# Probability spread in the second-batch attention units: block stores issued from the Activation queue, one completion semaphore per store, and a reordered Activation schedule

A Trainium2 kernel in raw Bass, reviewed for correctness before it was run.

## The reference

~~~python
import numpy as np
import jax
import jax.numpy as jnp
def _softmax(x, axis=-1):
    return jax.nn.softmax(x, axis=axis)
def _gelu(x):
    return jax.nn.gelu(x, approximate=True)
def _silu(x):
    return jax.nn.silu(x)
def _sigmoid(x):
    return jax.nn.sigmoid(x)
def _layernorm(x, axis=-1, eps=1e-05):
    m = jnp.mean(x, axis=axis, keepdims=True)
    v = jnp.var(x, axis=axis, keepdims=True)
    return (x - m) / jnp.sqrt(v + eps)
def _scatter_add(tgt, idx, src, axis=0):
    return tgt.at[idx].add(src)
def _segment_sum(src, seg, n):
    return jax.ops.segment_sum(src, seg, n)
kernel_name = 'mk_perceiver_d1_seqx_r4_6521ad'
def setup_inputs(seed: int=0):
    np.random.seed(seed)
    _w = jnp.asarray
    def _rec_inputs():
        import jax
        import jax.numpy as jnp
        _rk = jax.random.key(seed)
        x = -0.0005146 + 1 * jax.random.normal(jax.random.fold_in(_rk, 1), (2, 64, 256), jnp.float32)
        _lenS = 64 - jax.random.randint(jax.random.fold_in(_rk, 7), (2,), 0, max(1, 64 // 4) + 1, jnp.int32)
        _lenS2 = 1024 - jax.random.randint(jax.random.fold_in(_rk, 8), (2,), 0, max(1, 1024 // 4) + 1, jnp.int32)
        _ctx_1024P = jax.random.normal(jax.random.fold_in(_rk, 11), (2, 16, 256), jnp.float32)
        _ctx_1024c = jax.random.dirichlet(jax.random.fold_in(_rk, 511), 0.3 * jnp.ones((16,), jnp.float32), (2, 1024))
        _ctx_1024t = jnp.einsum('bsk,bkd->bsd', _ctx_1024c, _ctx_1024P)
        _ctx_1024t = _ctx_1024t * jax.lax.rsqrt(jnp.mean(jnp.square(_ctx_1024t)) + 1e-12) * 0.953939
        ctx_1024 = -0.000392918 + 0.999932 * (_ctx_1024t + 0.3 * jax.random.normal(jax.random.fold_in(_rk, 611), (2, 1024, 256), jnp.float32))
        _validS = jnp.arange(64)[None, :] < _lenS[:, None]
        _validS2 = jnp.arange(1024)[None, :] < _lenS2[:, None]
        _causal = jnp.tril(jnp.ones((64, 64), dtype=bool))
        mask_BxS2_bf1 = jnp.ones((2, 1024), dtype=bool)
        return (x, ctx_1024, mask_BxS2_bf1)
    x, ctx_1024, mask_BxS2_bf1 = _rec_inputs()
    def _L0_xattn_setup():
        import jax, jax.numpy as jnp
        import numpy as np
        DIM = 256
        DIM_LATENT = 256
        DIM_HEAD = 64
        HEADS = 16
        INNER = HEADS * DIM_HEAD
        def layernorm(x, g, b, eps=1e-05):
            m = jnp.mean(x, axis=-1, keepdims=True)
            v = jnp.mean((x - m) ** 2, axis=-1, keepdims=True)
            return (x - m) / jnp.sqrt(v + eps) * g + b
        def rmsnorm(x, gamma, eps=1e-08):
            n = jnp.linalg.norm(x, axis=-1, keepdims=True) * x.shape[-1] ** (-0.5)
            return x / jnp.maximum(n, eps) * gamma
        key = jax.random.key(seed)
        ks = jax.random.split(key, 8)
        b, n, m = (4, 1024, 128)
        x = jax.random.normal(ks[0], (b, n, DIM), dtype=jnp.float32)
        latents = jax.random.normal(ks[1], (b, m, DIM_LATENT), dtype=jnp.float32)
        mask = jnp.ones((b, n), dtype=bool)
        s = 0.02
        return {'x': x, 'latents': latents, 'mask': mask, 'ln_x_g': jnp.ones((DIM,), jnp.float32), 'ln_x_b': jnp.zeros((DIM,), jnp.float32), 'ln_l_g': jnp.ones((DIM_LATENT,), jnp.float32), 'ln_l_b': jnp.zeros((DIM_LATENT,), jnp.float32), 'qn_g': jnp.ones((DIM_HEAD,), jnp.float32), 'kn_g': jnp.ones((DIM_HEAD,), jnp.float32), 'Wq': jax.random.normal(ks[2], (DIM_LATENT, INNER), jnp.float32) * s, 'Wkv': jax.random.normal(ks[3], (DIM, 2 * INNER), jnp.float32) * s, 'Wout': jax.random.normal(ks[4], (INNER, DIM_LATENT), jnp.float32) * s, 'bout': jnp.zeros((DIM_LATENT,), jnp.float32)}
    _L0_xattn_all = _L0_xattn_setup()
    _L0_xattn_in = {k: v for k, v in _L0_xattn_all.items() if k in ('ln_x_g', 'ln_x_b', 'ln_l_g', 'ln_l_b', 'qn_g', 'kn_g', 'Wq', 'Wkv', 'Wout', 'bout')}
    del _L0_xattn_all
    def _L0_attn_setup():
        import jax, jax.numpy as jnp
        import numpy as np
        SEQ, BATCH, HIDDEN = (512, 2, 256)
        NUM_HEADS, HEAD_DIM = (16, 64)
        LN_EPS = 1e-06
        NEG_INF = -10000000000.0
        key = jax.random.key(seed)
        k1, k2, k3 = jax.random.split(key, 3)
        inputs_q = jax.random.normal(k1, (SEQ, BATCH, HIDDEN), dtype=jnp.float32)
        ln_scale = jnp.ones((HIDDEN,), dtype=jnp.float32)
        ln_bias = jnp.zeros((HIDDEN,), dtype=jnp.float32)
        qkv_kernel = jax.random.normal(k2, (HIDDEN, 3, NUM_HEADS * HEAD_DIM), dtype=jnp.float32) / np.sqrt(HIDDEN).astype(np.float32)
        out_kernel = jax.random.normal(k3, (NUM_HEADS * HEAD_DIM, HIDDEN), dtype=jnp.float32) / np.sqrt(NUM_HEADS * HEAD_DIM).astype(np.float32)
        return {'inputs_q': inputs_q, 'ln_scale': ln_scale, 'ln_bias': ln_bias, 'qkv_kernel': qkv_kernel, 'out_kernel': out_kernel}
    _L0_attn_all = _L0_attn_setup()
    _L0_attn_in = {k: v for k, v in _L0_attn_all.items() if k in ('ln_scale', 'ln_bias', 'qkv_kernel', 'out_kernel')}
    del _L0_attn_all
    def _L0_ffn_setup():
        import jax, jax.numpy as jnp
        import numpy as np
        LN_EPS = 1e-05
        def entmax15(z):
            z = z / 2.0
            z = z - jnp.max(z, axis=-1, keepdims=True)
            zs = -jnp.sort(-z, axis=-1)
            k = jnp.arange(1, z.shape[-1] + 1, dtype=z.dtype)
            mean = jnp.cumsum(zs, axis=-1) / k
            meansq = jnp.cumsum(zs * zs, axis=-1) / k
            ss = k * (meansq - jnp.square(mean))
            delta = (1.0 - ss) / k
            tau = mean - jnp.sqrt(jnp.clip(delta, 0.0))
            support = jnp.sum((tau <= zs).astype(jnp.int32), axis=-1, keepdims=True)
            tau_star = jnp.take_along_axis(tau, support - 1, axis=-1)
            return jnp.square(jnp.clip(z - tau_star, 0.0))
        def layernorm_noaffine(v):
            m = jnp.mean(v, axis=-1, keepdims=True)
            var = jnp.mean(jnp.square(v - m), axis=-1, keepdims=True)
            return (v - m) / jnp.sqrt(var + LN_EPS)
        def cp_mumoe(x, gate, Win, Wout):
            ones = jnp.ones(x.shape[:-1] + (1,), x.dtype)
            xb = jnp.concatenate([x, ones], axis=-1)
            z = jnp.einsum('btd,dr->btr', xb, Win) * gate
            return jnp.einsum('btr,or->bto', z, Wout)
        key = jax.random.key(seed)
        ks = jax.random.split(key, 8)
        B, T, D, O, D2, E, R = (8, 512, 256, 1024, 256, 16, 128)
        s = lambda k, shape, scale: jax.random.normal(k, shape, jnp.float32) * scale
        return {'x': s(ks[0], (B, T, D), 1.0), 'proj': s(ks[1], (D, E), D ** (-0.5)), 'C1': s(ks[2], (E, R), E ** (-0.5)), 'Win1': s(ks[3], (D + 1, R), D ** (-0.5)), 'Wout1': s(ks[4], (O, R), R ** (-0.5)), 'C2': s(ks[5], (E, R), E ** (-0.5)), 'Win2': s(ks[6], (O + 1, R), O ** (-0.5)), 'Wout2': s(ks[7], (D2, R), R ** (-0.5))}
    _L0_ffn_all = _L0_ffn_setup()
    _L0_ffn_in = {k: v for k, v in _L0_ffn_all.items() if k in ('proj', 'C1', 'Win1', 'Wout1', 'C2', 'Win2', 'Wout2')}
    del _L0_ffn_all
    return {'x': x, 'ctx_1024': ctx_1024, 'mask_BxS2_bf1': mask_BxS2_bf1, 'L0_xattn_ln_x_g': _L0_xattn_in['ln_x_g'], 'L0_xattn_ln_x_b': _L0_xattn_in['ln_x_b'], 'L0_xattn_ln_l_g': _L0_xattn_in['ln_l_g'], 'L0_xattn_ln_l_b': _L0_xattn_in['ln_l_b'], 'L0_xattn_qn_g': _L0_xattn_in['qn_g'], 'L0_xattn_kn_g': _L0_xattn_in['kn_g'], 'L0_xattn_Wq': _L0_xattn_in['Wq'], 'L0_xattn_Wkv': _L0_xattn_in['Wkv'], 'L0_xattn_Wout': _L0_xattn_in['Wout'], 'L0_xattn_bout': _L0_xattn_in['bout'], 'L0_attn_ln_scale': _L0_attn_in['ln_scale'], 'L0_attn_ln_bias': _L0_attn_in['ln_bias'], 'L0_attn_qkv_kernel': _L0_attn_in['qkv_kernel'], 'L0_attn_out_kernel': _L0_attn_in['out_kernel'], 'L0_ffn_proj': _L0_ffn_in['proj'], 'L0_ffn_C1': _L0_ffn_in['C1'], 'L0_ffn_Win1': _L0_ffn_in['Win1'], 'L0_ffn_Wout1': _L0_ffn_in['Wout1'], 'L0_ffn_C2': _L0_ffn_in['C2'], 'L0_ffn_Win2': _L0_ffn_in['Win2'], 'L0_ffn_Wout2': _L0_ffn_in['Wout2']}
def reference(x, ctx_1024, mask_BxS2_bf1, L0_xattn_ln_x_g, L0_xattn_ln_x_b, L0_xattn_ln_l_g, L0_xattn_ln_l_b, L0_xattn_qn_g, L0_xattn_kn_g, L0_xattn_Wq, L0_xattn_Wkv, L0_xattn_Wout, L0_xattn_bout, L0_attn_ln_scale, L0_attn_ln_bias, L0_attn_qkv_kernel, L0_attn_out_kernel, L0_ffn_proj, L0_ffn_C1, L0_ffn_Win1, L0_ffn_Wout1, L0_ffn_C2, L0_ffn_Win2, L0_ffn_Wout2):
    import jax
    import jax.numpy as jnp
    def _L0_xattn_ref(x, latents, mask, ln_x_g, ln_x_b, ln_l_g, ln_l_b, qn_g, kn_g, Wq, Wkv, Wout, bout):
        import jax, jax.numpy as jnp
        import numpy as np
        DIM = 256
        DIM_LATENT = 256
        DIM_HEAD = 64
        HEADS = 16
        INNER = HEADS * DIM_HEAD
        def layernorm(x, g, b, eps=1e-05):
            m = jnp.mean(x, axis=-1, keepdims=True)
            v = jnp.mean((x - m) ** 2, axis=-1, keepdims=True)
            return (x - m) / jnp.sqrt(v + eps) * g + b
        def rmsnorm(x, gamma, eps=1e-08):
            n = jnp.linalg.norm(x, axis=-1, keepdims=True) * x.shape[-1] ** (-0.5)
            return x / jnp.maximum(n, eps) * gamma
        b, n, _ = x.shape
        m = latents.shape[1]
        h, d = (HEADS, DIM_HEAD)
        scale = d ** (-0.5)
        xn = layernorm(x, ln_x_g, ln_x_b)
        ln = layernorm(latents, ln_l_g, ln_l_b)
        q = (ln @ Wq).reshape(b, m, h, d).transpose(0, 2, 1, 3)
        kv = jnp.concatenate([xn @ Wkv, ln @ Wkv], axis=1)
        kv = kv.reshape(b, n + m, 2, h, d)
        k = kv[:, :, 0].transpose(0, 2, 1, 3)
        v = kv[:, :, 1].transpose(0, 2, 1, 3)
        qn = rmsnorm(q, qn_g) * scale
        kn = rmsnorm(k, kn_g)
        sim = jnp.einsum('bhid,bhjd->bhij', qn, kn)
        max_neg = -jnp.finfo(sim.dtype).max
        padded_mask = jnp.concatenate([mask, jnp.ones((b, m), bool)], axis=1)
        sim = jnp.where(padded_mask[:, None, None, :], sim, max_neg)
        attn = jax.nn.softmax(sim.astype(jnp.float32), axis=-1).astype(sim.dtype)
        out = jnp.einsum('bhij,bhjd->bhid', attn, v)
        out = out.transpose(0, 2, 1, 3).reshape(b, m, h * d)
        return out @ Wout + bout
    def _L0_attn_ref(inputs_q, ln_scale, ln_bias, qkv_kernel, out_kernel):
        import jax, jax.numpy as jnp
        import numpy as np
        SEQ, BATCH, HIDDEN = (512, 2, 256)
        NUM_HEADS, HEAD_DIM = (16, 64)
        LN_EPS = 1e-06
        NEG_INF = -10000000000.0
        s, b, h = inputs_q.shape
        mu = jnp.mean(inputs_q, axis=-1, keepdims=True)
        var = jnp.mean(jnp.square(inputs_q - mu), axis=-1, keepdims=True)
        ln_out = (inputs_q - mu) * jax.lax.rsqrt(var + LN_EPS) * ln_scale + ln_bias
        qkv = jnp.einsum('sbh,htk->stbk', ln_out, qkv_kernel)
        q = qkv[:, 0].reshape(s, b, NUM_HEADS, HEAD_DIM)
        k = qkv[:, 1].reshape(s, b, NUM_HEADS, HEAD_DIM)
        v = qkv[:, 2].reshape(s, b, NUM_HEADS, HEAD_DIM)
        scale = 1.0 / np.sqrt(HEAD_DIM).astype(np.float32)
        logits = jnp.einsum('qbhd,kbhd->bhqk', q, k) * scale
        causal = jnp.tril(jnp.ones((s, s), dtype=bool))
        logits = jnp.where(causal[None, None], logits, jnp.asarray(NEG_INF, logits.dtype))
        attn = jax.nn.softmax(logits, axis=-1)
        ctx = jnp.einsum('bhqk,kbhd->qbhd', attn, v).reshape(s, b, NUM_HEADS * HEAD_DIM)
        return jnp.einsum('sbk,kh->sbh', ctx, out_kernel)
    def _L0_ffn_ref(x, proj, C1, Win1, Wout1, C2, Win2, Wout2):
        import jax, jax.numpy as jnp
        import numpy as np
        LN_EPS = 1e-05
        def entmax15(z):
            z = z / 2.0
            z = z - jnp.max(z, axis=-1, keepdims=True)
            zs = -jnp.sort(-z, axis=-1)
            k = jnp.arange(1, z.shape[-1] + 1, dtype=z.dtype)
            mean = jnp.cumsum(zs, axis=-1) / k
            meansq = jnp.cumsum(zs * zs, axis=-1) / k
            ss = k * (meansq - jnp.square(mean))
            delta = (1.0 - ss) / k
            tau = mean - jnp.sqrt(jnp.clip(delta, 0.0))
            support = jnp.sum((tau <= zs).astype(jnp.int32), axis=-1, keepdims=True)
            tau_star = jnp.take_along_axis(tau, support - 1, axis=-1)
            return jnp.square(jnp.clip(z - tau_star, 0.0))
        def layernorm_noaffine(v):
            m = jnp.mean(v, axis=-1, keepdims=True)
            var = jnp.mean(jnp.square(v - m), axis=-1, keepdims=True)
            return (v - m) / jnp.sqrt(var + LN_EPS)
        def cp_mumoe(x, gate, Win, Wout):
            ones = jnp.ones(x.shape[:-1] + (1,), x.dtype)
            xb = jnp.concatenate([x, ones], axis=-1)
            z = jnp.einsum('btd,dr->btr', xb, Win) * gate
            return jnp.einsum('btr,or->bto', z, Wout)
        a = entmax15(layernorm_noaffine(jnp.einsum('btd,de->bte', x, proj)))
        g1 = jnp.einsum('bte,er->btr', a, C1)
        h = cp_mumoe(x, g1, Win1, Wout1)
        h = jax.nn.gelu(h, approximate=False)
        g2 = jnp.einsum('bte,er->btr', a, C2)
        return cp_mumoe(h, g2, Win2, Wout2)
    x = x + _L0_xattn_ref(ctx_1024, _layernorm(x, axis=-1), mask_BxS2_bf1, L0_xattn_ln_x_g, L0_xattn_ln_x_b, L0_xattn_ln_l_g, L0_xattn_ln_l_b, L0_xattn_qn_g, L0_xattn_kn_g, L0_xattn_Wq, L0_xattn_Wkv, L0_xattn_Wout, L0_xattn_bout)
    x = x + _L0_attn_ref(_layernorm(x, axis=-1), L0_attn_ln_scale, L0_attn_ln_bias, L0_attn_qkv_kernel, L0_attn_out_kernel)
    x = x + _L0_ffn_ref(_layernorm(x, axis=-1), L0_ffn_proj, L0_ffn_C1, L0_ffn_Win1, L0_ffn_Wout1, L0_ffn_C2, L0_ffn_Win2, L0_ffn_Wout2)
    return x
_drawn_inputs = setup_inputs
def setup_inputs(seed=0):
    import zlib
    import numpy as np
    out = dict(_drawn_inputs(seed))
    spreads = {'L0_xattn_ln_x_g': (1.0, 0.6),
     'L0_xattn_ln_x_b': (0.0, 0.379),
     'L0_xattn_ln_l_g': (1.0, 0.6),
     'L0_xattn_ln_l_b': (0.0, 0.8),
     'L0_xattn_qn_g': (1.0, 0.6),
     'L0_xattn_kn_g': (1.0, 0.6),
     'L0_xattn_bout': (0.0, 0.1),
     'L0_attn_ln_scale': (1.0, 0.2),
     'L0_attn_ln_bias': (0.0, 0.1)}
    factors = {'L0_ffn_proj': 5.316,
     'L0_ffn_C1': 5.294,
     'L0_ffn_Win1': 5.576,
     'L0_ffn_Wout1': 5.562,
     'L0_ffn_C2': 4.936,
     'L0_ffn_Win2': 4.996,
     'L0_ffn_Wout2': 5.228}
    for name, (base, spread) in spreads.items():
        noise = np.random.default_rng([zlib.crc32(name.encode()), seed]).standard_normal(out[name].shape)
        drawn = base * np.exp(spread * noise) if base else spread * noise
        out[name] = jnp.asarray(drawn.astype(out[name].dtype))
    for name, factor in factors.items():
        out[name] = (out[name] * factor).astype(out[name].dtype)
    return out
~~~

## The kernel before

This version passed the check below.

Parts that the change does not touch are left out, as marked.

~~~python
import math
from contextlib import ExitStack
import concourse.bass as bass
from concourse import mybir
F32 = mybir.dt.float32
F32R = mybir.dt.float32r
BF16 = mybir.dt.bfloat16
ACT = mybir.ActivationFunctionType
ALU = mybir.AluOpType
AX = mybir.AxisListType
P = 128
BIG = 3.0e38
def perceiver_layer(nc, x, ctx, mask, ln_x_g, ln_x_b, ln_l_g, ln_l_b, qn_g, kn_g, Wq, Wkv, Wout, bout,
                    ln_scale, ln_bias, qkv_kernel, out_kernel, proj, C1, Win1, Wout1, C2, Win2, Wout2, out):
    B, M, D = x.shape
    J = ctx.shape[1]
    INNER = Wq.shape[1]
    DH = qn_g.shape[0]
    H = INNER // DH
    DC = D // P
    G = H // 2
    NT = J // P
    KW = J + M
    NB = NT + 1
    TILES = B * NT + 1
    UNITS = B * G
    FA = B * NT // 2
    QI = 2
    LT = 4
    ITEMS_A = FA + 2
    ITEMS = TILES + 1
    BLOCKED = range(ITEMS_A + 1, ITEMS - 2)
    QD = P // 4
    SPREAD = G + 2
    R = C1.shape[1]
    E = proj.shape[1]
    O = Wout1.shape[0]
    OC = O // P
# ... lines 39 to 47 left out
    with ExitStack() as stack:
        def sb(name, shape, dt=F32):
            return stack.enter_context(nc.sbuf_tensor(name, shape, dt))
        def sem(name):
            return stack.enter_context(nc.semaphore(name))
        def shared(first, then):
            with nc.sbuf_tensor(*first) as a:
# ... lines 55 to 156 left out
        p_spread = nc.dram_tensor("p_spread", [UNITS - SPREAD, P, J], F32, kind="Internal").ap()
        p_blocks = [xnh_room[:, 0:NT // 2, :].rearrange("p k d -> p (k d)"),
                    xnl_room[:, NT // 2:NT, :].rearrange("p k d -> p (k d)")]
        p_back = [xnh_room[:, NT // 2:NT, :].rearrange("p k d -> p (k d)"),
                  xnl_room[:, 0:NT // 2, :].rearrange("p k d -> p (k d)")]
        def pt_count(u, c):
            return 3 * u + c + 1 if u < SPREAD else 3 * SPREAD + u - SPREAD + 1
        def split_count(u, c):
            return 3 * u + c + 1 if u < SPREAD else 3 * SPREAD + 2 * (u - SPREAD) + (2 if c == 2 else 1)
        def spread_blocks(ap):
            return ap.rearrange("p (i c r) -> p c i r", i=4, r=QD)
        def probs_rows(ap):
            return ap[:, 0:NT, :].rearrange("p c (i r) -> p c i r", i=4)
        spread = nc.dram_tensor("spread", [len(BLOCKED), P, J], F32, kind="Internal").ap()
# ... lines 171 to 180 left out
        banks = stack.enter_context(nc.psum_tensor("banks", [P, 8, 512], F32))
# ... lines 182 to 186 left out
        w_bout = sem("w_bout")
        w_gain = sem("w_gain")
        w_mask = sem("w_mask")
        ones_ready = sem("ones_ready")
        lat_sd = sem("lat_sd")
        w_cols = sem("w_cols")
        cols_ps = sem("cols_ps")
        cols_ready = sem("cols_ready")
        x0T_ready = sem("x0T_ready")
        z1_ready = sem("z1_ready")
        w_ctx = [sem(f"w_ctx{s}") for s in range(4)]
        w_lat = sem("w_lat")
        consts = sem("consts")
        same_ready = sem("same_ready")
        zeroed = sem("zeroed")
        lat_mv = sem("lat_mv")
        eps_ready = sem("eps_ready")
        lat_hat = sem("lat_hat")
        ln_ready = sem("ln_ready")
        lnh_ready = sem("lnh_ready")
        lns_ready = sem("lns_ready")
        dchain = sem("dchain")
        pchain = sem("pchain")
        wk_hi = sem("wk_hi")
        wk_hi_dve = sem("wk_hi_dve")
        wk_lo = sem("wk_lo")
        mask_ready = sem("mask_ready")
        mv_ready = sem("mv_ready")
        rstd_ready = sem("rstd_ready")
        xhat_ready = sem("xhat_ready")
        xhat_act = sem("xhat_act")
        xg_ready = sem("xg_ready")
        xn_ready = sem("xn_ready")
        xnh_ready = sem("xnh_ready")
        xnl_ready = sem("xnl_ready")
        xt_ps = sem("xt_ps")
        xth_ready = sem("xth_ready")
        xtl_ready = sem("xtl_ready")
        lnT_ready = sem("lnT_ready")
        k_ps = sem("k_ps")
        sq_ready = sem("sq_ready")
        n2_ready = sem("n2_ready")
        sd_ready = sem("sd_ready")
        rnp_ready = sem("rnp_ready")
        kn_ready = sem("kn_ready")
        kt_ps = sem("kt_ps")
        kt_ready = sem("kt_ready")
        kb_ready = sem("kb_ready")
        kb_stored = sem("kb_stored")
        kq_landed = sem("kq_landed")
        pb_ready = sem("pb_ready")
        mh_ps = sem("mh_ps")
        pb_stored = sem("pb_stored")
        pq_landed = [sem("pq_landed0"), sem("pq_landed1")]
        qg_ready = sem("qg_ready")
        qbd_ready = sem("qbd_ready")
        s_ps = sem("s_ps")
        kh_ready = sem("kh_ready")
        kl_ready = sem("kl_ready")
        max_ready = sem("max_ready")
        exp_ready = sem("exp_ready")
        twice_ready = sem("twice_ready")
        rinv_ready = sem("rinv_ready")
        pt_ps = sem("pt_ps")
        pth_ready = sem("pth_ready")
        ptl_ready = sem("ptl_ready")
        u_ps = sem("u_ps")
        un_ready = sem("un_ready")
        ut_ps = sem("ut_ps")
        ut_ready = sem("ut_ready")
        o_ps = sem("o_ps")
        o_ready = sem("o_ready")
        w_tail = {k: sem("w_" + k) for k in ("qkv", "outk", "wout", "rows2", "ffn_a", "ffn_b", "c", "bias")}
        xb_ready = sem("xb_ready")
        t_mv = sem("t_mv")
        t_rs = sem("t_rs")
        y_ps = sem("y_ps")
        l_sd_ready = sem("l_sd_ready")
        o_last = sem("o_last")
        utl_ps = sem("utl_ps")
        uT_last = sem("uT_last")
        omean_ready = sem("omean_ready")
        e_ve_ready = sem("e_ve_ready")
        h_ready = sem("h_ready")
        hT_ps = sem("hT_ps")
        hT_ready = sem("hT_ready")
        q2_ps = sem("q2_ps")
        k2_ps = sem("k2_ps")
        v2_ps = sem("v2_ps")
        q2_ready = sem("q2_ready")
        hd_ready = sem("hd_ready")
        pr_ready = sem("pr_ready")
        dl_ps = sem("dl_ps")
        v2_ready = sem("v2_ready")
        w_ready = sem("w_ready")
        cT_ready = sem("cT_ready")
        y2_ps = sem("y2_ps")
        f_ready = sem("f_ready")
        t1_ready = sem("t1_ready")
        fT_ps = sem("fT_ps")
        fT_ready = sem("fT_ready")
        e_ps = sem("e_ps")
        z1_ps = sem("z1_ps")
        delta_ready = sem("delta_ready")
        root_ready = sem("root_ready")
# ... lines 292 to 346 left out
        def split_unit(u):
            return u <= SPREAD + 1 and u % G > 0
        def splits(u):
            return u - u // G
        def v2_bank(h):
            return banks[:, 6 + h, :].rearrange("p (g s i) -> p g s i", g=4, s=2)
        def t3_bank(u, c):
# ... lines 354 to 357 left out
            if u >= G and c == 2:
                return 2 if u < SPREAD else (0, 6)[u % 2]
            return 0 if c != 1 or u < G else 6
        def u_bank(u):
# ... lines 362 to 372 left out
        def _(sp):
# ... lines 374 to 382 left out
                if k == 0:
                    sp.dma_start(wraw[:, :, 512:1024], wkv_v[:, :, 512:1024]).then_inc(w_k[1], 16)
                if k == 1:
                    sp.wait_ge(w_k[1], 16)
                    sp.dma_start(rows[:, 0, :], row(ln_x_g)).then_inc(w_rows, 16)
                    sp.dma_start(rows[:, 1, :], row(ln_x_b)).then_inc(w_rows, 16)
                if k == 2:
                    sp.dma_start(wq_sb, wq_v).then_inc(w_q, 16)
                if k == 3:
                    for b in range(B):
                        sp.dma_start(mask8[:, b, :], mask[b:b + 1, :].to_broadcast([P, J])).then_inc(w_mask, 16)
                    with nc.allow_non_contiguous_dma(reason="four gain columns"):
                        for i, g in enumerate((qn_g, kn_g)):
                            for h in range(2):
                                sp.dma_start(qg[h * DH:(h + 1) * DH, i:i + 1],
                                             g.rearrange("(d a) -> d a", a=1)).then_inc(w_gain, 16)
                if k == 12:
                    sp.dma_start(rows[:, 2, :], row(bout)).then_inc(w_bout, 16)
                if k == 10:
                    sp.wait_ge(ln_ready, 1)
                    for b in range(B):
                        for half in range(2):
                            sp.dma_start(lat2[half * M:(half + 1) * M, b, :], lnf[b * M:(b + 1) * M, :]).then_inc(w_lat, 16)
            for i in BLOCKED:
                sp.wait_ge(kb_ready, blocked(i + 1))
                sp.dma_start(spread[blocked(i)], keys_home(i)).then_inc(kb_stored, 16)
                sp.wait_ge(kb_stored, 16 * blocked(i + 1))
                for c in range(4):
                    sp.dma_start(keys_home(i)[c * QD:(c + 1) * QD, :].rearrange("a (i m) -> a i m", i=4),
                                 spread[blocked(i)][:, c * D:(c + 1) * D].rearrange("(i a) m -> a i m", i=4)
                                 ).then_inc(kq_landed, 16)
            sp.wait_ge(k_ps, 2 * ITEMS)
            sp.dma_start(wout_sb[:, :, :], wout_v).then_inc(w_tail["wout"], 16)
            sp.wait_ge(s_ps, G)
            sp.dma_start(qkv_sb, qkv_v).then_inc(w_tail["qkv"], 16)
            sp.dma_start(cw[0:E, 0:R], C1).then_inc(w_tail["c"], 16)
            sp.dma_start(cw[0:E, R:2 * R], C2).then_inc(w_tail["c"], 16)
            sp.dma_start(proj_sb, proj.rearrange("(c p) e -> p c e", p=P)).then_inc(w_tail["c"], 16)
            sp.wait_ge(kt_ps, 2 * by_matmul(ITEMS))
            sp.wait_ge(kb_ready, blocked(ITEMS))
            sp.dma_start(win2_sb, Win2[0:O, :].rearrange("(c p) r -> p c r", p=P)).then_inc(w_tail["ffn_b"], 16)
            sp.wait_ge(xt_ps, TILES)
            sp.wait_ge(xnl_ready, B * NT)
            sp.dma_start(win1_sb, Win1[0:D, :].rearrange("(c p) r -> p c r", p=P)).then_inc(w_tail["ffn_b"], 16)
            sp.dma_start(outk_sb[:, :, 0:D], outk_v).then_inc(w_tail["outk"], 16)
            with nc.allow_non_contiguous_dma(reason="two bias columns"):
                sp.dma_start(bcols[:, 0:1], Win1[D:D + 1, :].rearrange("a r -> r a")).then_inc(w_tail["bias"], 16)
                sp.dma_start(bcols[:, 1:2], Win2[O:O + 1, :].rearrange("a r -> r a")).then_inc(w_tail["bias"], 16)
            sp.dma_start(rows[:, 0, :], row(ln_scale)).then_inc(w_tail["rows2"], 16)
            sp.dma_start(rows[:, 1, :], row(ln_bias)).then_inc(w_tail["rows2"], 16)
            for u in range(SPREAD, UNITS):
                n = u - SPREAD
                sp.wait_ge(pb_ready, n + 1)
                sp.dma_start(p_spread[n], p_blocks[n % 2]).then_inc(pb_stored, 16)
                sp.wait_ge(pb_stored, 16 * (n + 1))
                if n >= 2:
                    sp.wait_ge(ptl_ready, split_count(u - 2, 0))
                for c in range(4):
                    sp.dma_start(p_back[n % 2][c * QD:(c + 1) * QD, :].rearrange("a (i m) -> a i m", i=4),
                                 p_spread[n][:, c * D:(c + 1) * D].rearrange("(i a) m -> a i m", i=4)
                                 ).then_inc(pq_landed[n % 2], 16)
            for q in range(4):
                sp.dma_start(wout1_sb[32 * q:32 * q + 32, :].rearrange("p (c r) -> p c r", r=32),
                             Wout1[:, 32 * q:32 * q + 32].rearrange("(c p) r -> p c r", p=32)).then_inc(w_tail["ffn_a"], 16)
            for q in range(4):
                sp.dma_start(wout2_sb[32 * q:32 * q + 32, :].rearrange("p (c r) -> p c r", r=32),
                             Wout2[:, 32 * q:32 * q + 32].rearrange("(c p) r -> p c r", p=32)).then_inc(w_tail["ffn_a"], 16)
            sp.wait_ge(out_ready, 1)
            sp.dma_start(out_rows, tail["fo"]).then_inc(stored, 16)
            sp.wait_ge(stored, 16)
        @block.gpsimd
        def _(pool):
            own = [0]
            def link(ins):
                own[0] += 1
                ins.then_inc(pchain, 1)
                pool.wait_ge(pchain, own[0])
            def rsqrt_var(mean_var, var_eps, dst, eps, scale=1.0):
                link(nc.gpsimd.tensor_scalar(var_eps, mean_var[:, 1:2], scale, eps, ALU.mult, ALU.add))
                return nc.gpsimd.tensor_tensor(dst, var_eps, mhalf[:, 0:1], ALU.pow)
            def tile_rstd(k):
                pool.wait_ge(mv_ready, k + 1)
                last = rsqrt_var(mv[:, k % 4, :], ve[:, k % 4:k % 4 + 1], rstd[:, k % 4:k % 4 + 1], 1e-5)
                if centered_by_act(k):
                    link(last)
                    last = nc.gpsimd.tensor_scalar(nmr[:, k % 4:k % 4 + 1], mv[:, k % 4, 0:1], -1.0, rstd[:, k % 4:k % 4 + 1],
                                                   ALU.mult, ALU.mult)
                last.then_inc(rstd_ready, 1)
            def norm_scale(k):
                wait_centered(pool, k)
                if k == 0:
                    pool.wait_ge(w_rows, 32)
                else:
                    pool.wait_ge(xn_ready, k)
                nc.gpsimd.tensor_tensor(xg[:, :], raw[:, k % 4, :], rows[:, 0, :], ALU.mult).then_inc(xg_ready, 1)
            def norm_shift(k):
                pool.wait_ge(xg_ready, k + 1)
                if k >= 2:
                    pool.wait_ge(xt_ps, k)
                    pool.wait_ge(xnl_ready, k - 1)
                nc.gpsimd.tensor_tensor(xn[:, k % 2, :], xg[:, :], rows[:, 1, :], ALU.add).then_inc(xn_ready, 1)
            def context_low(k):
                pool.wait_ge(xnh_ready, k + 1)
                nc.gpsimd.tensor_tensor(xnl[:, k, :], xn[:, k % 2, :], xnh[:, k, :].bitcast(F32),
                                        ALU.subtract).then_inc(xnl_ready, 1)
            def latents_twice(u):
                pool.wait_ge(exp_ready, u + 1)
# ... lines 490 to 556 left out
        def _(act):
# ... lines 558 to 600 left out
                else:
                    b, t = divmod(n - 1, NT)
                    if n == FA + 1 and h == 0:
                        act.wait_ge(lns_ready, 1)
                    if b == 0:
                        ins = nc.scalar.activation(knT[:, 0, 4 * h:4 * h + 4, t * P:(t + 1) * P],
                                                   bank.rearrange("p (g j) -> p g j", g=4), ACT.Copy)
                    else:
                        home = keys_home(i).rearrange("p (i g r) -> p g i r", i=4, r=QD)
                        ins = nc.scalar.activation(home[:, 4 * h:4 * h + 4], bank.rearrange("p (g i r) -> p g i r", g=4, i=4),
                                                   ACT.Copy)
                ins.then_inc(kt_ready, 1)
            def queries(h, e):
                act.wait_ge(kt_ready, 2 * QI + h + 1)
                act.wait_ge(qg_ready, 1)
                act.wait_ge(zeroed, 1)
                pairs = qbd[:, :, :].rearrange("p (b g) i -> p b g i", b=B)
                e0, e1 = e * DH, (e + 1) * DH
                nc.scalar.activation(pairs[e0:e1, :, 4 * h:4 * h + 4, e * M:(e + 1) * M],
                                     qT[e0:e1, h, :].rearrange("p (g b i) -> p b g i", g=4, b=B), ACT.Copy,
                                     scale=qg[e0:e1, 3:4]).then_inc(qbd_ready, 1)
            def exponentials(u):
                act.wait_ge(max_ready, u + 1)
                nc.scalar.activation(sp2[:, u % 2, 0:KW], sp2[:, u % 2, 0:KW], ACT.Exp, bias=nmax[:, u:u + 1], scale=-1.0,
                                     accum_out=rsum[:, u:u + 1]).then_inc(exp_ready, 1)
            def unit_high(u):
                b, g = divmod(u, G)
                act.wait_ge(kt_ready, 2 * (ITEMS_A if b == 0 else by_matmul(ITEMS)))
                if b == 1:
                    act.wait_ge(kq_landed, 64 * blocked(ITEMS))
                act.wait_ge(qbd_ready, 4)
                if u == 1:
                    act.wait_ge(wk_lo, 2)
                else:
                    act.wait_ge(s_ps, u - 1)
                nc.scalar.activation(qh[:, u % 2, :], qbd[:, u, :], ACT.Copy)
                nc.scalar.activation(as_keys(kh[:, u % 2, :], b), keys_of(knT, b, g, 0, J), ACT.Copy).then_inc(kh_ready, 1)
            def probs_high(u, c):
                j0, j1 = T3[c]
                act.wait_ge(pt_ps, pt_count(u, c))
                act.wait_ge(u_ps, u)
                nc.scalar.activation(pth[:, j0:j1, :], banks[:, t3_bank(u, c), 0:(j1 - j0) * P].rearrange(
                    "p (j r) -> p j r", j=j1 - j0), ACT.Copy).then_inc(pth_ready, 1)
            def spread_high(u):
                n = u - SPREAD
                act.wait_ge(pq_landed[n % 2], 64 * (n // 2 + 1))
                if u == SPREAD:
                    act.wait_ge(u_ps, u)
                else:
                    act.wait_ge(mh_ps, n)
                    act.wait_ge(ptl_ready, split_count(u - 1, 0))
                nc.scalar.activation(probs_rows(pth), spread_blocks(p_back[n % 2]), ACT.Copy).then_inc(pth_ready, 1)
            def mix_out(u):
                act.wait_ge(u_ps, u + 1)
                act.wait_ge(rinv_ready, u + 1)
                act.wait_ge(ut_ps, u)
                for cols in ((slice(0, P), slice(P, D)) if u == UNITS - 1 else (slice(0, D),)):
                    nc.scalar.activation(un[:, cols], banks[:, u_bank(u), cols], ACT.Copy,
                                         scale=rinv[:, u:u + 1]).then_inc(un_ready, 1)
            def mixT_out(u):
                if u == UNITS - 1:
                    act.wait_ge(utl_ps, 1)
                    act.wait_ge(o_ps, u)
                    nc.scalar.activation(uT[:, 0, :], banks[:, 3, 0:P], ACT.Copy).then_inc(ut_ready, 1)
                    return
                act.wait_ge(ut_ps, u + 1)
                act.wait_ge(o_ps, u)
                nc.scalar.activation(uT[:, :, :], banks[:, u_bank(u), D:2 * D].rearrange("p (c r) -> p c r", c=DC),
                                     ACT.Copy).then_inc(ut_ready, 1)
            def heads_out(u):
                b, g = divmod(u, G)
                act.wait_ge(o_ps, u + 1)
                for h in range(1 if u == UNITS - 1 else 2):
                    last = nc.scalar.activation(oT[h * DH:(h + 1) * DH, g, b * M:(b + 1) * M],
                                                banks[h * DH:(h + 1) * DH, u_bank(u), h * M:(h + 1) * M], ACT.Copy)
                last.then_inc(o_ready, 1)
            def wk_high(h):
                act.wait_ge(w_k[h], 16)
                cols = slice(h * 512, (h + 1) * 512)
                nc.scalar.activation(wkh[:, :, cols], wraw[:, :, cols], ACT.Copy).then_inc(wk_hi, 1)
            act.wait_ge(ones_ready, 1)
            nc.scalar.activation(warm[:, 1:2], warm[:, 0:1], ACT.Sqrt)
            act.wait_ge(eps_ready, 1)
            act.wait_ge(lat_mv, 1)
            nc.scalar.activation(lve, lmv[:, 1:2], ACT.Sqrt, bias=lat_eps, scale=1.0 + 1e-5).then_inc(lat_sd, 1)
            act.wait_ge(w_k[0], 16)
            nc.scalar.activation(wkh[:, 0, 0:512], wraw[:, 0, 0:512], ACT.Copy).then_inc(wk_hi, 1)
            act.wait_ge(cols_ps, 1)
            nc.scalar.activation(gcols, banks[:, 6, 0:4 * DC], ACT.Copy).then_inc(cols_ready, 1)
            act.wait_ge(cols_ready, 1)
            act.wait_ge(xt_ps, 1)
            scaled(xth[:, 0], 0).then_inc(xth_ready, 1)
            scaled(lnTf, 0).then_inc(lnT_ready, 1)
            wk_high(1)
            squares(0, 0)
            act.wait_ge(xt_ps, 2)
            scaled(xth[:, 1], 1).then_inc(xth_ready, 1)
            squares(0, 1)
            scaled(x0Tf, 1).then_inc(x0T_ready, 1)
            for i in range(ITEMS_A):
                if i >= 2:
                    keys_out(i - 2, 0)
                    keys_out(i - 2, 1)
                if i == 5:
                    act.dma_start(wv[:, :, :], wkv_v[:, :, INNER:2 * INNER]).then_inc(w_v, 16)
# ... lines 706 to 744 left out
            for u in range(G - 1):
# ... lines 746 to 749 left out
                if u > 0:
                    mixT_out(u - 1)
                if i not in BLOCKED:
                    keys_out(i, 0)
                    keys_out(i, 1)
                if u > 0:
                    xt_high(tile(i + 1))
                probs_high(u, 1)
                if u > 0:
                    heads_out(u - 1)
                if u == 0:
                    context_high(ITEMS_A)
                else:
                    squares(i + 1, 0)
                    squares(i + 1, 1)
                if u in (2, 3):
                    mask_bias(1, u == 3)
                probs_high(u, 2)
                if i + 1 < B * NT:
                    context_high(i + 1)
                if split_unit(u + 2):
                    unit_high(u + 2)
                exponentials(u + 1)
            u = G - 1
            mix_out(u - 1)
            probs_high(u, 0)
            mixT_out(u - 1)
            keys_out(ITEMS - 1, 0)
            keys_out(ITEMS - 1, 1)
            probs_high(u, 1)
            heads_out(u - 1)
            unit_high(G + 1)
            probs_high(u, 2)
            unit_high(G + 2)
            exponentials(G)
            mix_out(G - 1)
            probs_high(G, 0)
            mixT_out(G - 1)
            probs_high(G, 1)
            exponentials(G + 1)
            probs_high(G, 2)
            heads_out(G - 1)
            exponentials(G + 2)
            unit_high(G + 3)
            mix_out(G)
            probs_high(G + 1, 0)
            probs_high(G + 1, 1)
            mixT_out(G)
            probs_high(G + 1, 2)
            heads_out(G)
            exponentials(G + 3)
            mix_out(G + 1)
            spread_high(SPREAD)
            exponentials(G + 4)
            mixT_out(G + 1)
            probs_high(SPREAD, 2)
            heads_out(G + 1)
            exponentials(G + 5)
            for u in range(SPREAD + 1, UNITS):
                if u - 2 >= SPREAD:
                    mixT_out(u - 2)
                spread_high(u)
                mix_out(u - 1)
                if u - 2 >= SPREAD:
                    heads_out(u - 2)
                probs_high(u, 2)
                if u + 3 < UNITS:
                    exponentials(u + 3)
            mixT_out(UNITS - 2)
            heads_out(UNITS - 2)
            nc.scalar.activation(warm[:, 1:2], warm[:, 0:1], ACT.Sqrt)
            mix_out(UNITS - 1)
            mixT_out(UNITS - 1)
            heads_out(UNITS - 1)
            act.wait_ge(ks_ready, 2)
            act.wait_ge(t_mv, 1)
            nc.scalar.activation(l_sd, t_mvv[:, 1:2], ACT.Sqrt, bias=l_eps, scale=1.0 + 1e-6).then_inc(l_sd_ready, 1)
            act.wait_ge(hT_ps, 1)
            act.wait_ge(s_ps, UNITS)
            nc.scalar.activation(hT3[:, 0, 0:2, :], banks[:, 1, 0:P].rearrange("p (s i) -> p s i", s=2),
                                 ACT.Copy).then_inc(hT_ready, 1)
            nc.scalar.activation(warm[:, 1:2], warm[:, 0:1], ACT.Sigmoid)
            act.wait_ge(q2_ps, 1)
            nc.scalar.activation(tail["q2"], banks[:, 4, :], ACT.Copy).then_inc(q2_ready, 1)
            def values_out(h):
                act.wait_ge(v2_ps, h + 1)
                nc.scalar.activation(cT4[:, 4 * h:4 * h + 4, 0, :], v2_bank(h)[:, :, 0, :], ACT.Copy).then_inc(v2_ready, 1)
            def weights_out(h):
                act.wait_ge(dl_ps, h + 1)
                nc.scalar.activation(tail["w1"][:, h * 4 * M:(h + 1) * 4 * M], banks[:, 3 if h == 0 else 0, 0:4 * M],
                                     ACT.Sigmoid, scale=DH ** -0.5).then_inc(w_ready, 1)
            values_out(0)
            weights_out(0)
            weights_out(1)
            values_out(1)
            nc.scalar.activation(warm[:, 1:2], warm[:, 0:1], ACT.Sqrt)
            for c in range(DC):
                act.wait_ge(fT_ps, c + 1)
                nc.scalar.activation(hT[:, c, :], banks[:, (0, 4)[c], 0:P], ACT.Copy).then_inc(fT_ready, 1)
            act.wait_ge(delta_ready, 1)
            nc.scalar.activation(cs2, cs2, ACT.Sqrt).then_inc(root_ready, 1)
            act.wait_ge(fT_ps, DC + 1)
            nc.scalar.activation(tail["hg"][:, 0:D], banks[:, 6, 0:D], ACT.Copy).then_inc(fT_ready, 1)
            act.wait_ge(z1_ps, 1)
            act.wait_ge(w_tail["bias"], 32)
            nc.scalar.activation(tail["z1"], banks[:, 3, 0:P], ACT.Identity, bias=bcols[:, 0:1]).then_inc(z1_ready, 1)
            act.wait_ge(aT_ps, 1)
            nc.scalar.activation(tail["aT"][0:E, :], banks[0:E, 4, 0:P], ACT.Square).then_inc(aT_ready, 1)
            nc.scalar.activation(warm[:, 1:2], warm[:, 0:1], ACT.Gelu)
            act.wait_ge(g_ps, 2)
            nc.scalar.activation(tail["zg"], banks[:, 6, 0:P], ACT.Copy).then_inc(g_ready, 1)
            for h in range(2):
                act.wait_ge(h1_ps, h + 1)
                nc.scalar.activation(tail["hg"][:, h * 512:(h + 1) * 512], banks[:, h, :], ACT.Gelu).then_inc(h1_ready, 1)
        @block.vector
        def _(dve):
            own = [0]
            def link(ins):
                own[0] += 1
# ... lines 869 to 902 left out
                    full = x0Tf
                nc.vector.tensor_tensor(xtl[:, n % 2, :, :], full, xth[:, n % 2, :, :].bitcast(F32),
                                        ALU.subtract).then_inc(xtl_ready, 1)
            def key_norm2(i, h):
                dve.wait_ge(sq_ready, 2 * i + h + 1)
                mark(nc.vector.tensor_reduce(n2[:, i % 2, 8 * h:8 * h + 8],
                                             sk[:, i % 2, h * 512:(h + 1) * 512].rearrange("p (h d) -> p h d", d=DH),
                                             AX.X, ALU.add))
            def key_clamp(i):
                dve.wait_ge(dchain, own[0])
                nc.vector.tensor_scalar(n2[:, i % 2, :], n2[:, i % 2, :], 1.0 / DH, 1e-16, ALU.mult, ALU.max).then_inc(n2_ready, 1)
            def key_scale(i, h):
                if i > ITEMS_A:
                    dve.wait_ge(rnp_ready, i - ITEMS_A)
                nc.vector.tensor_tensor(
                    sk[:, i % 2, h * 512:(h + 1) * 512].rearrange("p (h d) -> p h d", d=DH),
                    banks[:, k_bank(i, h), :].rearrange("p (h d) -> p h d", d=DH),
                    rn[:, i % 2, 8 * h:8 * h + 8].to_broadcast([P, 8, DH]), ALU.mult).then_inc(kn_ready, 1)
            def key_blocks(i):
                dve.wait_ge(kn_ready, 2 * i + 2)
                if i == BLOCKED[0]:
                    dve.wait_ge(lns_ready, 1)
                nc.vector.transpose(keys_home(i).rearrange("p (j g r) -> p g j r", j=4, r=QD),
                                    sk[:, i % 2, :].rearrange("p (g j r) -> p g j r", g=G, r=QD)).then_inc(kb_ready, 1)
            def logits_max(u):
                dve.wait_ge(s_ps, u + 1)
                if u % G == 0:
                    dve.wait_ge(mask_ready, 2 * (u // G) + 2)
                if u >= 2:
                    dve.wait_ge(pt_ps, pt_count(u - 2, 2))
                nc.vector.tensor_tensor_reduce(out=sp2[:, u % 2, 0:KW], in0=logits_ps, in1=mbias[:, u // G, :], scale=-1.0,
                                               scalar=BIG, op0=ALU.add, op1=ALU.min,
                                               accum_out=nmax[:, u:u + 1]).then_inc(max_ready, 1)
            def inverse_sum(u):
                dve.wait_ge(exp_ready, u + 1)
                nc.vector.reciprocal(rinv[:, u:u + 1], rsum[:, u:u + 1]).then_inc(rinv_ready, 1)
            def probs_low(u, c):
                j0, j1 = T3[c]
                dve.wait_ge(pth_ready, split_count(u, c))
                nc.vector.tensor_tensor(ptl[:, j0:j1, :], banks[:, t3_bank(u, c), 0:(j1 - j0) * P].rearrange(
                    "p (j r) -> p j r", j=j1 - j0), pth[:, j0:j1, :].bitcast(F32), ALU.subtract).then_inc(ptl_ready, 1)
            def spread_low(u):
                dve.wait_ge(pth_ready, split_count(u, 0))
                dve.wait_ge(u_ps, u)
                nc.vector.tensor_tensor(probs_rows(ptl), spread_blocks(p_back[u % 2]), probs_rows(pth).bitcast(F32),
                                        ALU.subtract).then_inc(ptl_ready, 1)
            def prob_blocks(u):
                dve.wait_ge(exp_ready, u + 1)
                n = u - SPREAD
                if n < 2:
                    dve.wait_ge(u_ps, G)
                else:
                    dve.wait_ge(pb_stored, 16 * (n - 1))
                nc.vector.transpose(p_blocks[n % 2].rearrange("p (j c r) -> p c j r", j=4, r=QD),
                                    sp2[:, u % 2, 0:J].rearrange("p (c j r) -> p c j r", c=NT, r=QD)).then_inc(pb_ready, 1)
            def out_means(j):
                dve.wait_ge(w_tail["outk"], 16)
                mark(nc.vector.tensor_reduce(omean[:, j:j + 2], outk_sb[:, j:j + 2, 0:D], AX.X, ALU.add))
            def unit_low(u):
                b, g = divmod(u, G)
                dve.wait_ge(kh_ready, splits(u))
                if u > 2:
                    dve.wait_ge(s_ps, u - 1)
                nc.vector.tensor_tensor(ql[:, u % 2, :], qbd[:, u, :], qh[:, u % 2, :].bitcast(F32), ALU.subtract)
                nc.vector.tensor_tensor(keys_of(kl, b, g, 0, J), keys_of(knT, b, g, 0, J),
                                        as_keys(kh[:, u % 2, :].bitcast(F32), b), ALU.subtract).then_inc(kl_ready, 1)
            nc.vector.memset(warm[:, 0:1], 1.0).then_inc(ones_ready, 1)
            for h in range(2):
                for e in range(2):
                    last = nc.vector.memset(same_head[h * DH:(h + 1) * DH, e * DH:(e + 1) * DH], 1.0 if e == h else 0.0)
            last.then_inc(same_ready, 1)
            dve.wait_ge(w_x, 16)
            stats(xb[:, :], lmv, lst).then_inc(lat_mv, 1)
            dve.wait_ge(lat_mv, 1)
            dve.wait_ge(lat_sd, 1)
            link(nc.vector.reciprocal(lrs, lve))
            center(latg, xb[:, :], lmv[:, 0:1], lrs).then_inc(lat_hat, 1)
            dve.wait_ge(w_k[0], 16)
            nc.vector.tensor_copy(wkh[:, 1, 0:512], wraw[:, 1, 0:512]).then_inc(wk_hi_dve, 1)
            tile_stats(0)
            def wk_low(h):
                dve.wait_ge(wk_hi, h + 1)
                if h == 0:
                    dve.wait_ge(wk_hi_dve, 1)
                cols = slice(h * 512, (h + 1) * 512)
                nc.vector.tensor_tensor(wkl[:, :, cols], wraw[:, :, cols], wkh[:, :, cols].bitcast(F32),
                                        ALU.subtract).then_inc(wk_lo, 1)
            wk_low(0)
            xt_low(0)
            tile_center(0)
            wk_low(1)
            tile_stats(1)
            key_norm2(0, 0)
            key_norm2(0, 1)
            for i in range(ITEMS_A):
                if i > 0:
                    key_norm2(i, 0)
                    key_norm2(i, 1)
                if i > 1:
                    tile_mv(i + 3)
                key_clamp(i)
                if i == 0:
                    xt_low(1)
                if i <= 1:
                    tile_stats(i + 2)
# ... lines 1008 to 1092 left out
            logits_max(G + 4)
            spread_low(SPREAD)
            prob_blocks(G + 4)
            probs_low(SPREAD, 2)
            logits_max(G + 5)
            inverse_sum(G + 4)
            prob_blocks(G + 5)
            inverse_sum(G + 5)
            for u in range(SPREAD + 1, UNITS):
                spread_low(u)
                probs_low(u, 2)
# ... lines 1104 to 1217 left out
        def _(pe):
# ... lines 1219 to 1326 left out
            def probs_transposed(u, c):
# ... lines 1328 to 1339 left out
                if u == G - 1:
# ... lines 1341 to 1344 left out
                    else:
                        pe.wait_ge(ptl_ready, 3 * u + 1)
                elif u >= SPREAD:
                    pe.wait_ge(ptl_ready, split_count(u - 2, 2) if u > SPREAD + 1 else split_count(SPREAD - 1, u - SPREAD))
                elif u > G:
                    pe.wait_ge(ptl_ready, split_count(u - 1, c))
# ... lines 1351 to 1512 left out
            mix_transposed(G + 1)
            mix_high(SPREAD)
            values(G + 1)
            for u in range(SPREAD + 1, UNITS):
                mix_low(u - 1)
                mix_latents(u - 1)
                if u - 2 >= SPREAD:
                    values(u - 2)
                if u + 1 < UNITS:
# ... lines 1522 to 1626 left out
_NAMES = ["x", "ctx_1024", "mask_BxS2_bf1", "L0_xattn_ln_x_g", "L0_xattn_ln_x_b", "L0_xattn_ln_l_g", "L0_xattn_ln_l_b",
# ... lines 1628 to 1630 left out
def kernel(**inputs):
# ... lines 1632 to 1636 left out
    for name in _NAMES:
# ... lines 1638 to 1641 left out
        args.append(nc.dram_tensor(f"in_{name}", a.shape, mybir.dt.from_np(a.dtype), kind="ExternalInput").ap())
    shape = np.shape(inputs["x"])
    args.append(nc.dram_tensor("out_0", shape, F32, kind="ExternalOutput").ap())
# ... lines 1645 to 1648 left out
~~~

## The change

For units 10 to 15 the probabilities are block-transposed on VectorE, stored to DRAM and read back in spread order. The change issues the stores of the last four units from the Activation queue as soon as their blocks exist, so that the sync queue no longer serialises each store behind earlier read-backs and their buffer wait. Each store gets its own completion semaphore, because stores from two queues can now be in flight together. The copy-out `mixT_out` of unit 10 also moves ahead of `exponentials(14)` to release its consumer sooner.

~~~diff
--- before.py
+++ after.py
@@ -235,9 +235,9 @@
         kb_stored = sem("kb_stored")
         kq_landed = sem("kq_landed")
         pb_ready = sem("pb_ready")
         mh_ps = sem("mh_ps")
-        pb_stored = sem("pb_stored")
+        pb_stored = [sem(f"pb_stored{n}") for n in range(UNITS - SPREAD)]
         pq_landed = [sem("pq_landed0"), sem("pq_landed1")]
         qg_ready = sem("qg_ready")
         qbd_ready = sem("qbd_ready")
         s_ps = sem("s_ps")
@@ -431,11 +431,12 @@
             sp.dma_start(rows[:, 0, :], row(ln_scale)).then_inc(w_tail["rows2"], 16)
             sp.dma_start(rows[:, 1, :], row(ln_bias)).then_inc(w_tail["rows2"], 16)
             for u in range(SPREAD, UNITS):
                 n = u - SPREAD
-                sp.wait_ge(pb_ready, n + 1)
-                sp.dma_start(p_spread[n], p_blocks[n % 2]).then_inc(pb_stored, 16)
-                sp.wait_ge(pb_stored, 16 * (n + 1))
+                if n < 2:
+                    sp.wait_ge(pb_ready, n + 1)
+                    sp.dma_start(p_spread[n], p_blocks[n]).then_inc(pb_stored[n], 16)
+                sp.wait_ge(pb_stored[n], 16)
                 if n >= 2:
                     sp.wait_ge(ptl_ready, split_count(u - 2, 0))
                 for c in range(4):
                     sp.dma_start(p_back[n % 2][c * QD:(c + 1) * QD, :].rearrange("a (i m) -> a i m", i=4),
@@ -649,8 +650,12 @@
                 else:
                     act.wait_ge(mh_ps, n)
                     act.wait_ge(ptl_ready, split_count(u - 1, 0))
                 nc.scalar.activation(probs_rows(pth), spread_blocks(p_back[n % 2]), ACT.Copy).then_inc(pth_ready, 1)
+            def store_blocks(u):
+                n = u - SPREAD
+                act.wait_ge(pb_ready, n + 1)
+                act.dma_start(p_spread[n], p_blocks[n % 2]).then_inc(pb_stored[n], 16)
             def mix_out(u):
                 act.wait_ge(u_ps, u + 1)
                 act.wait_ge(rinv_ready, u + 1)
                 act.wait_ge(ut_ps, u)
@@ -802,18 +807,23 @@
             spread_high(SPREAD)
             exponentials(G + 4)
             mixT_out(G + 1)
             probs_high(SPREAD, 2)
+            store_blocks(G + 4)
             heads_out(G + 1)
             exponentials(G + 5)
             for u in range(SPREAD + 1, UNITS):
-                if u - 2 >= SPREAD:
+                if u - 2 > SPREAD:
                     mixT_out(u - 2)
                 spread_high(u)
                 mix_out(u - 1)
+                if u + 2 < UNITS:
+                    store_blocks(u + 2)
                 if u - 2 >= SPREAD:
                     heads_out(u - 2)
                 probs_high(u, 2)
+                if u == SPREAD + 1:
+                    mixT_out(u - 1)
                 if u + 3 < UNITS:
                     exponentials(u + 3)
             mixT_out(UNITS - 2)
             heads_out(UNITS - 2)
@@ -951,9 +961,9 @@
                 n = u - SPREAD
                 if n < 2:
                     dve.wait_ge(u_ps, G)
                 else:
-                    dve.wait_ge(pb_stored, 16 * (n - 1))
+                    dve.wait_ge(pb_stored[n - 2], 16)
                 nc.vector.transpose(p_blocks[n % 2].rearrange("p (j c r) -> p c j r", j=4, r=QD),
                                     sp2[:, u % 2, 0:J].rearrange("p (c j r) -> p c j r", c=NT, r=QD)).then_inc(pb_ready, 1)
             def out_means(j):
                 dve.wait_ge(w_tail["outk"], 16)
~~~

## The check

The check is the build for the chip, then a run in the instruction-level simulator with its race detector on. The run must end, and the outputs must be finite and agree with the reference within bounds. The ways it can end:

A. it passes
B. a data race: two accesses to the same memory (SBUF, PSUM or DRAM) that nothing orders, a PSUM bank conflict among them
C. a semaphore race: a wait that different increments can meet, or an increment or clear that is not ordered with a wait and can change what the wait sees
D. deadlock or hang: instructions wait on each other for ever, whether the build finds the cycle, the simulator stops, or the run times out
E. NaN or inf turns up in an output or on the way
F. wrong values: finite, but they differ from the reference by more than the check allows
G. a read of memory that was never written or still holds another tile's data, or an access out of bounds
H. the build refuses the kernel: no space, an operand or instruction that the hardware rules do not allow, or a check of the builder such as low-precision accumulation
I. the chip stops the program with an error

## The review, before the run

The numbers are G = 8, UNITS = 16 and SPREAD = 10, so n = 0..5 for units 10..15.

**Store coverage.** SP stores n = 0 and 1 (`if n < 2`). Activation stores unit 12 before its loop, then `store_blocks(u + 2)` for u = 11, 12, 13, which are units 13, 14, 15. Each n is stored once into its own `p_spread[n]`.

**Semaphores.** Each `pb_stored[n]` receives 16 from one DMA. SP waits for 16 on all six. VectorE waits on `pb_stored[n - 2]`, which is 0..3. No wait can be met by another store's increments. The Trainium skill's DMA page asks for one semaphore per in-flight slot, and this follows it. `pb_ready` still has one producer, with waits at n + 1. Five extra semaphores are few.

**p_blocks reuse.** `prob_blocks` for n overwrites the half that store n-2 read, and waits for exactly that store. Store n follows `act.wait_ge(pb_ready, n + 1)`. Safe.

**DRAM round trip and p_back.** SP loads n only after `sp.wait_ge(pb_stored[n], 16)`. The removed SP wait on `pb_ready` is implied, because the Activation queue waited for it before issuing the store. Loads for n >= 2 still wait for `ptl_ready` at `split_count(u - 2, 0)`. That follows both `spread_high` and `spread_low` of the unit that held the same half, and it also keeps the `pq_landed` generations apart. SP has seen all six stores before the `Wout1`/`Wout2` loads, as before.

**Deadlock, store by store.**
- Unit 12: VectorE needs `exp_ready` 13, `pth_ready` 31 for `spread_low(10)`, and store 0. `spread_high(10)` and `exponentials(12)` precede `store_blocks(12)` on Activation, and store 0 belongs to SP. No cycle.
- Unit 13: it needs `probs_low(10, 2)`, `logits_max(13)`, `exp_ready` 14 and store 1. `probs_high(10, 2)` and `exponentials(13)` both come before the loop.
- Unit 14: the store sits in trip 12. Its block transpose needs `exponentials(14)`, at the end of trip 11, and store 2.
- Unit 15: the store sits in trip 13. It needs `exponentials(15)`, at the end of trip 12, and store 3, issued in trip 11.

The VectorE loop body after `probs_low(u, 2)` is not shown. The last block transpose of the preamble is `prob_blocks(G + 5)`, so the loop should make unit u+3 in trip u, matching `exponentials(u + 3)`. If unit 14 were instead transposed after `probs_low(12, 2)`, `store_blocks(14)` would wait in front of the `probs_high(12, 2)` that it needs. Prior coverage through unit 13 makes that unlikely.

**Moved mixT_out.** Trip 11 now handles unit 10. Trips 13, 14, 15 handle 11, 12, 13, and units 14 and 15 follow the loop. Each occurs once and in order, so `ut_ready` counts hold.

`mixT_out(10)` needs `ut_ps` 11 and `o_ps` 10. `values(9)` is issued before the PE loop. `values(10)` follows `mix_low(11)` and `mix_latents(11)` directly, so `mix_transposed(10)` must be in PE trip 11. Its input comes from `mix_out(10)`, earlier on Activation. PE work in that trip should involve the transpose of unit 12 and later logits. Those need `exp_ready` 13 and VectorE maxima, not `exponentials(14)`. No cycle appears.

**Races from the move.** The copy keeps its own waits for the PSUM data and for the release of `uT`. It may now overlap `logits_max(14)`, so the banks must differ. The mix result must already survive the logits of later units, so sharing a bank is implausible. `heads_out(10)` stays in trip 12, after its producer.

**Legality and numerics.** Activation already issues the `wv` DMA. The store's source and destination APs are unchanged. No arithmetic, layout or dtype changes, and all 1024 columns are written before each store.

The least trusted place is the unseen order of the VectorE and PE loop bodies against the new Activation waits.

Chances: A 89%, B 4%, C 1%, D 4%, E 0.3%, F 0.5%, G 0.4%, H 0.6%, I 0.2%.

Forecast: A.

## The result

The version passed the check.

## An earlier try

An earlier version of this change failed with a semaphore race:

~~~text
SemaphoreRace: Activation (I-1088) increments semaphore 161:pb_stored from 32 to 48 and is not ordered after SP (I-164)'s wait for it >= 32, which can be met by SP (I-162) (incremented it to 32) and also by this update: on hardware the wait may pass after either.
~~~

From that version to this one:

~~~diff
--- before.py
+++ after.py
@@ -230,19 +230,19 @@
         rnp_ready = sem("rnp_ready")
         kn_ready = sem("kn_ready")
         kt_ps = sem("kt_ps")
         kt_ready = sem("kt_ready")
         kb_ready = sem("kb_ready")
         kb_stored = sem("kb_stored")
         kq_landed = sem("kq_landed")
         pb_ready = sem("pb_ready")
         mh_ps = sem("mh_ps")
-        pb_stored = sem("pb_stored")
+        pb_stored = [sem(f"pb_stored{n}") for n in range(UNITS - SPREAD)]
         pq_landed = [sem("pq_landed0"), sem("pq_landed1")]
         qg_ready = sem("qg_ready")
         qbd_ready = sem("qbd_ready")
         s_ps = sem("s_ps")
         kh_ready = sem("kh_ready")
         kl_ready = sem("kl_ready")
         max_ready = sem("max_ready")
         exp_ready = sem("exp_ready")
         twice_ready = sem("twice_ready")
@@ -428,20 +428,20 @@
             with nc.allow_non_contiguous_dma(reason="two bias columns"):
                 sp.dma_start(bcols[:, 0:1], Win1[D:D + 1, :].rearrange("a r -> r a")).then_inc(w_tail["bias"], 16)
                 sp.dma_start(bcols[:, 1:2], Win2[O:O + 1, :].rearrange("a r -> r a")).then_inc(w_tail["bias"], 16)
             sp.dma_start(rows[:, 0, :], row(ln_scale)).then_inc(w_tail["rows2"], 16)
             sp.dma_start(rows[:, 1, :], row(ln_bias)).then_inc(w_tail["rows2"], 16)
             for u in range(SPREAD, UNITS):
                 n = u - SPREAD
                 if n < 2:
                     sp.wait_ge(pb_ready, n + 1)
-                    sp.dma_start(p_spread[n], p_blocks[n]).then_inc(pb_stored, 16)
-                sp.wait_ge(pb_stored, 16 * (n + 1))
+                    sp.dma_start(p_spread[n], p_blocks[n]).then_inc(pb_stored[n], 16)
+                sp.wait_ge(pb_stored[n], 16)
                 if n >= 2:
                     sp.wait_ge(ptl_ready, split_count(u - 2, 0))
                 for c in range(4):
                     sp.dma_start(p_back[n % 2][c * QD:(c + 1) * QD, :].rearrange("a (i m) -> a i m", i=4),
                                  p_spread[n][:, c * D:(c + 1) * D].rearrange("(i a) m -> a i m", i=4)
                                  ).then_inc(pq_landed[n % 2], 16)
             for q in range(4):
                 sp.dma_start(wout1_sb[32 * q:32 * q + 32, :].rearrange("p (c r) -> p c r", r=32),
                              Wout1[:, 32 * q:32 * q + 32].rearrange("(c p) r -> p c r", p=32)).then_inc(w_tail["ffn_a"], 16)
@@ -648,19 +648,19 @@
                 if u == SPREAD:
                     act.wait_ge(u_ps, u)
                 else:
                     act.wait_ge(mh_ps, n)
                     act.wait_ge(ptl_ready, split_count(u - 1, 0))
                 nc.scalar.activation(probs_rows(pth), spread_blocks(p_back[n % 2]), ACT.Copy).then_inc(pth_ready, 1)
             def store_blocks(u):
                 n = u - SPREAD
                 act.wait_ge(pb_ready, n + 1)
-                act.dma_start(p_spread[n], p_blocks[n % 2]).then_inc(pb_stored, 16)
+                act.dma_start(p_spread[n], p_blocks[n % 2]).then_inc(pb_stored[n], 16)
             def mix_out(u):
                 act.wait_ge(u_ps, u + 1)
                 act.wait_ge(rinv_ready, u + 1)
                 act.wait_ge(ut_ps, u)
                 for cols in ((slice(0, P), slice(P, D)) if u == UNITS - 1 else (slice(0, D),)):
                     nc.scalar.activation(un[:, cols], banks[:, u_bank(u), cols], ACT.Copy,
                                          scale=rinv[:, u:u + 1]).then_inc(un_ready, 1)
             def mixT_out(u):
                 if u == UNITS - 1:
@@ -956,19 +956,19 @@
                 dve.wait_ge(u_ps, u)
                 nc.vector.tensor_tensor(probs_rows(ptl), spread_blocks(p_back[u % 2]), probs_rows(pth).bitcast(F32),
                                         ALU.subtract).then_inc(ptl_ready, 1)
             def prob_blocks(u):
                 dve.wait_ge(exp_ready, u + 1)
                 n = u - SPREAD
                 if n < 2:
                     dve.wait_ge(u_ps, G)
                 else:
-                    dve.wait_ge(pb_stored, 16 * (n - 1))
+                    dve.wait_ge(pb_stored[n - 2], 16)
                 nc.vector.transpose(p_blocks[n % 2].rearrange("p (j c r) -> p c j r", j=4, r=QD),
                                     sp2[:, u % 2, 0:J].rearrange("p (c j r) -> p c j r", c=NT, r=QD)).then_inc(pb_ready, 1)
             def out_means(j):
                 dve.wait_ge(w_tail["outk"], 16)
                 mark(nc.vector.tensor_reduce(omean[:, j:j + 2], outk_sb[:, j:j + 2, 0:D], AX.X, ALU.add))
             def unit_low(u):
                 b, g = divmod(u, G)
                 dve.wait_ge(kh_ready, splits(u))
                 if u > 2:
~~~

## Why

UNITS is 16 and SPREAD is 10, so n runs from 0 to 5 for units 10 to 15.

**Semaphore counting.** This was the riskiest place, and the earlier try decides it. That version kept one `pb_stored`, with `sp.wait_ge(pb_stored, 16 * (n + 1))`, and added stores from Activation.

SP's wait for 32 was meant to say that stores 0 and 1 had landed. Store 2, on Activation, follows `prob_blocks` for n = 2, which then waited for `16 * (n - 1)`, that is 16. That orders store 2 after store 0 only. Stores 1 and 2 could be in flight together, so stores 0 and 2 could make 32. SP would then read back `p_spread[1]` before it had landed.

The tool says the same: the wait for 32 "can be met by SP (I-162) (incremented it to 32) and also by this update". Counting alone, VectorE's wait for 32 at n = 3 had the same hole, and `p_blocks[1]` could be overwritten under store 1. The tool printed only SP's wait.

The kernel before was safe with one semaphore because one queue issued every store and waited for it before the next. Here every wait names its store: `sp.wait_ge(pb_stored[n], 16)` and `dve.wait_ge(pb_stored[n - 2], 16)`. Each semaphore gets 16 once, from SP for n = 0 and 1 and from `store_blocks` for n = 2 to 5.

**Reuse of `p_blocks`.** Halves alternate with n, so the transpose for n overwrites what store n - 2 read, and it waits for that very store. An index of n - 1 would name the other half. At n = 4 it would wait for store 3, and store 2 would be covered through VectorE's own earlier wait at n = 3 (not run).

**DRAM and `p_back`.** Read-backs remain on SP behind the store's completion. For n >= 2 the line `sp.wait_ge(ptl_ready, split_count(u - 2, 0))` remains, so the half of `p_back` has been read by both `spread_high` and `spread_low` of unit u - 2. For unit 12 the value is 31: 30 from units 0 to 9 and one from `spread_low(10)`.

**New waits on Activation.** Each `store_blocks` makes Activation wait for VectorE, so what VectorE needs must stand earlier on Activation.
- Unit 12: VectorE runs `spread_low(SPREAD)` and then `prob_blocks(G + 4)`. These need `spread_high(10)` and `exponentials(12)`, both before `store_blocks(G + 4)`.
- Unit 13: `exponentials(G + 5)` stands before the loop and the store is in trip 11.
- Unit 14: `exponentials(14)` ends trip 11 and the store is in trip 12. Store 2 precedes the loop.
- Unit 15: `exponentials(15)` ends trip 12 and the store is in trip 13. Store 3 is in trip 11.

Issuing unit 14's store one trip sooner, at the same place in the trip, would break this. `store_blocks(14)` in trip 11 would stand before the `exponentials(14)` that its block needs, and Activation would wait for ever (not run).

**Moved `mixT_out`.** Unit 10 is now served in trip 11, just before `exponentials(14)`, and `u - 2 > SPREAD` skips it in trip 12. Units 11 to 13 follow in trips 13 to 15, and 14 and 15 after the loop. Keeping `>=` would copy unit 10 twice and put `ut_ready` one ahead (not run).

**Not settled.** The VectorE and PE loop bodies are only partly printed. That no cycle or PSUM overlap lies there is shown by the passing run, not by lines. The pair of versions also does not show whether the moved `mixT_out` was needed, since the failing try differs only in the semaphore.

## On a chip

The pass counts a store as landed at its full increment of 16, and the Trainium skill's page on DMA says the same of the chip; it adds that two DMAs in flight on one semaphore can fill a count early by engine-wise increments, which the six semaphores exclude. No chip run and no timing is shown, so whether moving the stores to the Activation queue saves time stays open.

## The review in hindsight

The forecast was right. The deciding step was "No wait can be met by another store's increments", with one increment of 16 per semaphore counted over all six stores. The earlier try failed at exactly that point, so the attention went to the right place. The trip-by-trip check that each `exponentials` precedes the store depending on it was also sound.

Two points rest on likelihood. The order of the unseen VectorE loop was closed with "Prior coverage through unit 13 makes that unlikely". On the moved copy the review noted that it may now overlap `logits_max(14)` and closed this with "sharing a bank is implausible", which is an argument from likelihood. The passing run with the race detector closed it, not a line. The review also did not work out why a single counter fails once two queues issue the stores: store 2 is ordered after store 0 but not after store 1.

## What to carry to other kernels

When DMAs that shared one counting semaphore move from one serialised queue to two, list for each wait which increments could make up its count; if a later DMA that the wait is not meant to count is ordered only after some of the earlier ones, order it after all of them or give each DMA in flight its own semaphore. The Trainium skill's page on DMA asks for one semaphore per in-flight slot, and the earlier try here failed for want of it. When an engine's queue gains a wait in front of a DMA, check for each trip that everything the producer needs from that engine stands earlier in its program.
